# Rescheduled expert pairs, grouped loading of the expert weights, and moved waits and output projection in the software-pipelined Mamba plus MoE kernel

A Trainium2 kernel in raw Bass, reviewed for correctness before it was run.

## The reference

~~~python
import numpy as np
import jax
import jax.numpy as jnp
def _softmax(x, axis=-1):
    return jax.nn.softmax(x, axis=axis)
def _gelu(x):
    return jax.nn.gelu(x, approximate=True)
def _silu(x):
    return jax.nn.silu(x)
def _sigmoid(x):
    return jax.nn.sigmoid(x)
def _layernorm(x, axis=-1, eps=1e-05):
    m = jnp.mean(x, axis=axis, keepdims=True)
    v = jnp.var(x, axis=axis, keepdims=True)
    return (x - m) / jnp.sqrt(v + eps)
def _scatter_add(tgt, idx, src, axis=0):
    return tgt.at[idx].add(src)
def _segment_sum(src, seg, n):
    return jax.ops.segment_sum(src, seg, n)
kernel_name = 'mk_prb_d1_jaxref_r8_040e68'
def setup_inputs(seed: int=0):
    np.random.seed(seed)
    _w = jnp.asarray
    def _L0_attn_setup():
        import jax, jax.numpy as jnp
        import numpy as np
        from jax import lax
        B, L, H = (2, 128, 256)
        E, N, TR, K = (512, 16, 128, 4)
        key = jax.random.key(seed)
        ks = jax.random.split(key, 10)
        s = lambda d: 1.0 / np.sqrt(d)
        return {'input_states': jax.random.normal(ks[0], (B, L, H), jnp.float32), 'W_in': jax.random.normal(ks[1], (H, 2 * E), jnp.float32) * s(H), 'conv_kernel': jax.random.normal(ks[2], (E, 1, K), jnp.float32) * s(K), 'conv_bias': jax.random.normal(ks[3], (E,), jnp.float32) * 0.01, 'W_x': jax.random.normal(ks[4], (E, TR + 2 * N), jnp.float32) * s(E), 'W_dt': jax.random.normal(ks[5], (TR, E), jnp.float32) * s(TR), 'b_dt': jax.random.normal(ks[6], (E,), jnp.float32) * 0.01, 'W_out': jax.random.normal(ks[7], (E, H), jnp.float32) * s(E), 'A_log': jax.random.uniform(ks[8], (E, N), jnp.float32, 0.0, 2.0), 'D': jax.random.normal(ks[9], (E,), jnp.float32)}
    _L0_attn_in = _L0_attn_setup()
    def _L0_ffn_setup():
        import jax, jax.numpy as jnp
        import numpy as np
        B, S, H, E, K, I = (2, 128, 256, 32, 8, 96)
        key = jax.random.key(seed)
        ks = jax.random.split(key, 5)
        scaled = lambda k, shp, fan: jax.random.normal(k, shp, jnp.float32) * fan ** (-0.5)
        return {'hidden_states': jax.random.normal(ks[0], (B, S, H), jnp.float32), 'router_w': scaled(ks[1], (E, H), H), 'w_gate': scaled(ks[2], (E, H, I), H), 'w_up': scaled(ks[3], (E, H, I), H), 'w_down': scaled(ks[4], (E, I, H), I)}
    _L0_ffn_in = _L0_ffn_setup()
    _d = {'L0_attn_input_states': _L0_attn_in['input_states'], 'L0_attn_W_in': _L0_attn_in['W_in'], 'L0_attn_conv_kernel': _L0_attn_in['conv_kernel'], 'L0_attn_conv_bias': _L0_attn_in['conv_bias'], 'L0_attn_W_x': _L0_attn_in['W_x'], 'L0_attn_W_dt': _L0_attn_in['W_dt'], 'L0_attn_b_dt': _L0_attn_in['b_dt'], 'L0_attn_W_out': _L0_attn_in['W_out'], 'L0_attn_A_log': _L0_attn_in['A_log'], 'L0_attn_D': _L0_attn_in['D'], 'L0_ffn_router_w': _L0_ffn_in['router_w'], 'L0_ffn_w_gate': _L0_ffn_in['w_gate'], 'L0_ffn_w_up': _L0_ffn_in['w_up'], 'L0_ffn_w_down': _L0_ffn_in['w_down']}
    _x0 = _d['L0_attn_input_states']
    _d['L0_attn_input_states'] = jax.random.normal(jax.random.fold_in(jax.random.key(seed), 1), (16, 256, 256), dtype=_x0.dtype)
    del _x0
    return _d
def reference(L0_attn_input_states, L0_attn_W_in, L0_attn_conv_kernel, L0_attn_conv_bias, L0_attn_W_x, L0_attn_W_dt, L0_attn_b_dt, L0_attn_W_out, L0_attn_A_log, L0_attn_D, L0_ffn_router_w, L0_ffn_w_gate, L0_ffn_w_up, L0_ffn_w_down):
    def _L0_attn_ref(input_states, W_in, conv_kernel, conv_bias, W_x, W_dt, b_dt, W_out, A_log, D):
        import jax, jax.numpy as jnp
        import numpy as np
        from jax import lax
        B, L, H = (2, 128, 256)
        E, N, TR, K = (512, 16, 128, 4)
        b, l, _ = input_states.shape
        dtype = input_states.dtype
        proj = jnp.einsum('blh,he->bel', input_states, W_in)
        hidden, gate = jnp.split(proj, 2, axis=1)
        x = lax.conv_general_dilated(hidden, conv_kernel, window_strides=(1,), padding=((K - 1, K - 1),), feature_group_count=E)[..., :l]
        hidden = jax.nn.silu(x + conv_bias[None, :, None])
        hs_ble = hidden.transpose(0, 2, 1)
        ssm_p = jnp.einsum('ble,ed->bld', hs_ble, W_x)
        dt, Bm, Cm = jnp.split(ssm_p, [TR, TR + N], axis=-1)
        dts = jax.nn.softplus(jnp.einsum('blr,re->ble', dt, W_dt) + b_dt)
        A = -jnp.exp(A_log.astype(jnp.float32))
        dA = jnp.exp(dts[..., None] * A[None, None])
        dBu = dts[..., None] * Bm[:, :, None, :] * hs_ble[..., None]
        def step(state, inp):
            a, bu, c = inp
            state = a * state + bu
            y = jnp.einsum('ben,bn->be', state.astype(dtype), c)
            return (state, y)
        init = jnp.zeros((b, E, N), dtype=dtype)
        _, ys = lax.scan(step, init, (dA.transpose(1, 0, 2, 3), dBu.transpose(1, 0, 2, 3), Cm.transpose(1, 0, 2)))
        scan_out = ys.transpose(1, 2, 0)
        y = (scan_out + hidden * D[None, :, None]) * jax.nn.silu(gate)
        return jnp.einsum('bel,eh->blh', y, W_out)
    def _L0_ffn_ref(hidden_states, router_w, w_gate, w_up, w_down):
        import jax, jax.numpy as jnp
        import numpy as np
        B, S, H, E, K, I = (2, 128, 256, 32, 8, 96)
        Bq, Sq, Hd = hidden_states.shape
        x = hidden_states.reshape(-1, Hd)
        logits = x @ router_w.T
        probs = jax.nn.softmax(logits.astype(jnp.float32), axis=-1)
        rw, sel = jax.lax.top_k(probs, K)
        rw = rw / jnp.sum(rw, axis=-1, keepdims=True)
        rw = rw.astype(x.dtype)
        def body(acc, operand):
            e, wg, wu, wd = operand
            w_e = jnp.sum(jnp.where(sel == e, rw, jnp.zeros_like(rw)), axis=-1)
            h = jax.nn.silu(x @ wg) * (x @ wu)
            return (acc + h @ wd * w_e[:, None], None)
        acc0 = jnp.zeros_like(x)
        acc, _ = jax.lax.scan(body, acc0, (jnp.arange(E), w_gate, w_up, w_down))
        return acc.reshape(Bq, Sq, Hd)
    x = L0_attn_input_states
    xn = _layernorm(x, axis=-1)
    x = x + _L0_attn_ref(xn, L0_attn_W_in, L0_attn_conv_kernel, L0_attn_conv_bias, L0_attn_W_x, L0_attn_W_dt, L0_attn_b_dt, L0_attn_W_out, L0_attn_A_log, L0_attn_D) + _L0_ffn_ref(xn, L0_ffn_router_w, L0_ffn_w_gate, L0_ffn_w_up, L0_ffn_w_down)
    return x
_drawn_inputs = setup_inputs
def setup_inputs(seed=0):
    import zlib
    import numpy as np
    out = dict(_drawn_inputs(seed))
    spreads = {}
    factors = {'L0_attn_conv_bias': 8.0, 'L0_attn_b_dt': 22.201}
    for name, (base, spread) in spreads.items():
        noise = np.random.default_rng([zlib.crc32(name.encode()), seed]).standard_normal(out[name].shape)
        drawn = base * np.exp(spread * noise) if base else spread * noise
        out[name] = jnp.asarray(drawn.astype(out[name].dtype))
    for name, factor in factors.items():
        out[name] = (out[name] * factor).astype(out[name].dtype)
    return out
~~~

## The kernel before

This version passed the check below.

~~~python
from contextlib import ExitStack
import concourse.bass as bass
from concourse import mybir
F32 = mybir.dt.float32
ALU = mybir.AluOpType
ACT = mybir.ActivationFunctionType
AX_X = mybir.AxisListType.X
P = 128
def build(nc, x_d, w_in_d, conv_k_d, conv_b_d, w_x_d, w_dt_d, b_dt_d, w_out_d, a_log_d, d_d,
          router_d, w_gate_d, w_up_d, w_down_d, out_d):
    BLOCKS, T, H = x_d.shape
    E, NS = a_log_d.shape
    TAPS = conv_k_d.shape[2]
    R = w_dt_d.shape[0]
    X, _, U = w_gate_d.shape
    TT, HT, ET = T // P, H // P, E // P
    UT = X * U // P
    PAIRS = UT // 2
    TOPK = 8
    assert (TT, HT, ET, R, NS) == (2, 2, 4, P, 16) and BLOCKS % 2 == 0 and UT == 24
    PAIR_AT = [s for s in range(NS) if s % 4 != 1]
    assert len(PAIR_AT) == PAIRS
    FRONT = ["xnT", "logits", "hid0", "hid1", "gate0", "gate1", "weightsT", "low", "C", "dt0", "dt1"]
    READER = {"logits": "V", "gate0": "V", "gate1": "V"}
    NA = sum(READER.get(k, "A") == "A" for k in FRONT)
    NV = len(FRONT) - NA
    FRONT_AT = {s + 1: k for s, k in enumerate(FRONT)}
    GROUP = 3
    GROUPS = PAIRS // GROUP
    BCH = 4
    PIECES = []
    for e in range(4):
        for t in range(3):
            lo, hi = max(e * U, t * P), min((e + 1) * U, (t + 1) * P)
            if lo < hi:
                PIECES.append((t, lo - t * P, hi - t * P, e))
    TRI = 2 * GROUP // 3
    with ExitStack() as ctx:
        def sb(name, shape):
            return ctx.enter_context(nc.sbuf_tensor(name, shape, F32))
        def pb(name, shape):
            return ctx.enter_context(nc.psum_tensor(name, shape, F32))
        def sem(name):
            return ctx.enter_context(nc.semaphore(name))
        w_gate = sb("w_gate", [P, HT, UT * P])
        w_up = sb("w_up", [P, HT, UT * P])
        w_down = sb("w_down", [P, UT, H])
        w_in = sb("w_in", [P, HT, 2 * E])
        w_x = sb("w_x", [P, ET, R + 2 * NS])
        w_dt = sb("w_dt", [P, E])
        w_out = sb("w_out", [P, ET, H])
        router = sb("router", [P, HT, X])
        router_rows = sb("router_rows", [X, H])
        ident = sb("ident", [P, P])
        neg_a = sb("neg_a", [P, ET, NS])
        conv_k = sb("conv_k", [P, ET, TAPS])
        conv_b = sb("conv_b", [P, ET])
        b_dt = sb("b_dt", [P, ET])
        d_half = sb("d_half", [P, ET])
        x_in = sb("x_in", [P, TT, H])
        stats = sb("stats", [P, TT, 6])
        moments = sb("moments", [P, TT, 2])
        var_eps = sb("var_eps", [P, TT])
        minus_half = sb("minus_half", [P, TT])
        eps = sb("eps", [P, TT])
        rstd = sb("rstd", [P, TT])
        xn = sb("xn", [P, TT, H])
        xnT = sb("xnT", [P, 2, HT, T])
        lmax = sb("lmax", [P, TT])
        logit = sb("logit", [P, TT, X])
        expl = sb("expl", [P, TT, X])
        top = sb("top", [P, TT, TOPK])
        rest = sb("rest", [P, TT, X])
        topsum = sb("topsum", [P, TT])
        inv = sb("inv", [P, TT])
        rw = sb("rw", [P, TT, X])
        rwT = sb("rwT", [X, T])
        hp = sb("hp", [P, ET, T + TAPS - 1])
        conv = sb("conv", [P, ET, T])
        tmp = sb("tmp", [P, ET, T])
        u2 = sb("u2", [P, 2, ET, T])
        gate2 = sb("gate2", [P, 2, ET, T])
        dt = sb("dt", [P, 2, ET, T])
        du2 = sb("du2", [P, 2, ET, T])
        low = sb("low", [P, T])
        bcT = sb("bcT", [2 * NS, T])
        c_tok = sb("c_tok", [P, 2, TT, 2 * NS])
        b_rep = sb("b_rep", [P, NS, T])
        rw_rep = sb("rw_rep", [P, 2, 2 * GROUP, T])
        decay = sb("decay", [P, 2, ET, T])
        state = sb("state", [P, 2, ET, T])
        acc = sb("acc", [P, TT, E])
        moe = sb("moe", [P, 3, 2, T])
        res = sb("res", [P, TT, H])
        pair_ps = pb("pair_ps", [P, 2, 2, 2, T])
        turn_ps = pb("turn_ps", [P, TT, E])
        out_ps = pb("out_ps", [P, TT, H])
        front_ps = pb("front_ps", [P, 2, T])
        rw_dram = nc.dram_tensor("rw_dram", [2, X, T], F32).ap()
        b_dram = nc.dram_tensor("b_dram", [2, NS, T], F32).ap()
        w_small_loaded = sem("w_small_loaded")
        w_front_loaded = sem("w_front_loaded")
        w_pair_loaded = sem("w_pair_loaded")
        w_late_loaded = sem("w_late_loaded")
        zeroed = sem("zeroed")
        started = sem("started")
        ident_ready = sem("ident_ready")
        router_turned = sem("router_turned")
        router_ready = sem("router_ready")
        a_exp = sem("a_exp")
        a_ready = sem("a_ready")
        x_loaded = sem("x_loaded")
        stats_ready = sem("stats_ready")
        moments_ready = sem("moments_ready")
        var_ready = sem("var_ready")
        rstd_ready = sem("rstd_ready")
        xn_ready = sem("xn_ready")
        front_filled = sem("front_filled")
        front_read_a = sem("front_read_a")
        front_read_v = sem("front_read_v")
        lmax_ready = sem("lmax_ready")
        expl_ready = sem("expl_ready")
        top_ready = sem("top_ready")
        rw_step = sem("rw_step")
        rw_ready = sem("rw_ready")
        rw_stored = sem("rw_stored")
        b_stored = sem("b_stored")
        gate_tanh = sem("gate_tanh")
        gate_ready = sem("gate_ready")
        conv_step = sem("conv_step")
        conv_tanh = sem("conv_tanh")
        u2_ready = sem("u2_ready")
        z_ready = sem("z_ready")
        nabs_ready = sem("nabs_ready")
        soft_step = sem("soft_step")
        dt_ready = sem("dt_ready")
        du_ready = sem("du_ready")
        b_loaded = [sem(f"b_loaded{c}") for c in range(NS // BCH)]
        rw_loaded = [sem(f"rw_loaded{g}") for g in range(2)]
        decay_ready = sem("decay_ready")
        b_ready = sem("b_ready")
        scanned = sem("scanned")
        turned = sem("turned")
        added = sem("added")
        pair_filled = sem("pair_filled")
        pair_tanh = sem("pair_tanh")
        pair_mul = sem("pair_mul")
        pair_ready = sem("pair_ready")
        pair_used = sem("pair_used")
        y_turned = sem("y_turned")
        y_step = sem("y_step")
        y_ready = sem("y_ready")
        out_filled = sem("out_filled")
        res_loaded = sem("res_loaded")
        res_ready = sem("res_ready")
        stored = sem("stored")
        def wait_alone(eng, signal, value):
            if not isinstance(value, int):
                eng.wait_ge(started, 1)
            eng.wait_ge(signal, value)
        def act_reads(k):
            return sum(READER.get(f, "A") == "A" for f in FRONT[:k])
        def blocks(eng, body):
            body(0, 0, True, False)
            with eng.Fori(0, (BLOCKS - 2) // 2) as g:
                body(2 * g + 1, 1, False, False)
                body(2 * g + 2, 0, False, False)
            body(BLOCKS - 1, 1, False, True)
        block = ctx.enter_context(nc.Block())
        @block.sync
        def _(sp):
            def tokens(dram, i):
                return dram[i, :, :] if isinstance(i, int) else dram[bass.ds(i, 1), :, :].rearrange("o t h -> (o t) h")
            def load_x(i):
                sp.dma_start(x_in[:, :, :], tokens(x_d, i).rearrange("(c p) h -> p c h", p=P)).then_inc(x_loaded, 16)
            def load_res(i):
                sp.dma_start(res[:, :, :], tokens(x_d, i).rearrange("(c p) h -> p c h", p=P)).then_inc(res_loaded, 16)
            def load_rw(i, q, group):
                for t, lo, hi, e in PIECES:
                    dst = rw_rep[lo:hi, group % 2, t::3, :]
                    first = group * TRI * 4 + e
                    src = rw_dram[q, first:first + 4 * (TRI - 1) + 1:4, :]
                    sp.dma_start(dst, src[None, :, :].broadcast_to([hi - lo, TRI, T])).then_inc(rw_loaded[group % 2], 16)
            def load_b(q, c):
                src = b_dram[q, c * BCH:(c + 1) * BCH, :]
                sp.dma_start(b_rep[:, c * BCH:(c + 1) * BCH, :], src[None, :, :].broadcast_to([P, BCH, T])).then_inc(b_loaded[c], 16)
            load_x(0)
            sp.dma_start(router_rows[:, :], router_d).then_inc(w_small_loaded, 16)
            sp.dma_start(neg_a[:, :, :], a_log_d.rearrange("(c p) n -> p c n", p=P)).then_inc(w_small_loaded, 16)
            sp.dma_start(conv_k[:, :, :], conv_k_d.rearrange("(c p) o k -> p c (o k)", p=P)).then_inc(w_small_loaded, 16)
            for dst, src in ((conv_b, conv_b_d), (b_dt, b_dt_d), (d_half, d_d)):
                sp.dma_start(dst[:, :], src.rearrange("(c p) -> p c", p=P), allow_slow_non_contiguous=True).then_inc(w_small_loaded, 16)
            sp.dma_start(w_in[:, :, :], w_in_d.rearrange("(k p) e -> p k e", p=P)).then_inc(w_front_loaded, 16)
            sp.dma_start(w_x[:, :, :], w_x_d.rearrange("(k p) e -> p k e", p=P)).then_inc(w_front_loaded, 16)
            sp.dma_start(w_dt[:, :], w_dt_d).then_inc(w_front_loaded, 16)
            for k in range(HT):
                for dst, src in ((w_gate, w_gate_d), (w_up, w_up_d)):
                    sp.dma_start(dst[:, k, :].rearrange("p (e i) -> p e i", e=X),
                                 src[:, k * P:(k + 1) * P, :].rearrange("e p i -> p e i")).then_inc(w_pair_loaded, 16)
            sp.dma_start(w_down[:, :, :], w_down_d.rearrange("e i h -> (e i) h").rearrange("(j p) h -> p j h", p=P)).then_inc(w_late_loaded, 16)
            sp.dma_start(w_out[:, :, :], w_out_d.rearrange("(k p) h -> p k h", p=P)).then_inc(w_late_loaded, 16)
            sp.wait_ge(xn_ready, 1)
            load_x(1)
            sp.wait_ge(rw_stored, 16)
            load_rw(0, 0, 0)
            load_rw(0, 0, 1)
            sp.wait_ge(b_stored, 16)
            for c in range(NS // BCH):
                load_b(0, c)
            def store(i):
                wait_alone(sp, res_ready, i + 1)
                sp.dma_start(tokens(out_d, i).rearrange("(c p) h -> p c h", p=P), res[:, :, :]).then_inc(stored, 16)
            def residual(i, first):
                if not first:
                    wait_alone(sp, stored, i * 16)
                load_res(i)
            def main(i, q, first, last, ahead):
                if ahead:
                    sp.wait_ge(x_loaded, (i + 2) * 16)
                    sp.wait_ge(xn_ready, i + 2)
                    load_x(i + 2)
                if not first:
                    store(i - 1)
                    residual(i, False)
                else:
                    residual(0, True)
                for group in (2, 3):
                    sp.wait_ge(pair_ready, i * PAIRS + (group - 1) * GROUP)
                    load_rw(i, q, group)
                if last:
                    return
                wait_alone(sp, rw_stored, (i + 2) * 16)
                sp.wait_ge(pair_ready, i * PAIRS + 3 * GROUP)
                load_rw(i + 1, 1 - q, 0)
                wait_alone(sp, b_stored, (i + 2) * 16)
                for c in range(NS // BCH):
                    sp.wait_ge(b_ready, i * NS + (c + 1) * BCH)
                    load_b(1 - q, c)
                sp.wait_ge(pair_ready, (i + 1) * PAIRS)
                load_rw(i + 1, 1 - q, 1)
            main(0, 0, True, False, True)
            with sp.Fori(0, (BLOCKS - 2) // 2 - 1) as g:
                main(2 * g + 1, 1, False, False, True)
                main(2 * g + 2, 0, False, False, True)
            main(BLOCKS - 3, 1, False, False, True)
            main(BLOCKS - 2, 0, False, False, False)
            main(BLOCKS - 1, 1, False, True, False)
            store(BLOCKS - 1)
            sp.wait_ge(stored, BLOCKS * 16)
            sp.wait_ge(rw_stored, BLOCKS * 16)
            sp.wait_ge(b_stored, BLOCKS * 16)
        @block.gpsimd
        def _(pool):
            pool.memset(minus_half[:, :], -0.5).then_inc(started, 1)
            pool.memset(eps[:, :], 1e-5).then_inc(started, 1)
            pool.memset(ident[:, :], 0.0).then_inc(zeroed, 1)
            pool.memset(hp[:, :, 0:TAPS - 1], 0.0).then_inc(zeroed, 1)
            pool.memset(decay[:, :, :, 0:1], 0.0).then_inc(zeroed, 1)
            pool.wait_ge(zeroed, 1)
            pool.affine_select(out=ident[:, :], in_=ident[:, :], compare_op=ALU.not_equal, fill=1.0, base=0,
                               pattern=[[-1, P]], channel_multiplier=1).then_inc(ident_ready, 1)
            def norm(i):
                pool.wait_ge(started, 2)
                pool.wait_ge(moments_ready, i + 1)
                pool.tensor_tensor(var_eps[:, :], moments[:, :, 1], eps[:, :], ALU.add).then_inc(var_ready, 1)
                pool.wait_ge(var_ready, i + 1)
                pool.tensor_tensor(rstd[:, :], var_eps[:, :], minus_half[:, :], ALU.pow).then_inc(rstd_ready, 1)
            def step_input(i, q):
                pool.wait_ge(dt_ready, i + 1)
                pool.tensor_tensor(du2[:, q, :, :], u2[:, q, :, :], dt[:, q, :, :], ALU.mult).then_inc(du_ready, 1)
            def state_input(i, q, n, m):
                if n == 0:
                    pool.wait_ge(du_ready, i + 1)
                if n % BCH == 0:
                    pool.wait_ge(b_loaded[n // BCH], (i + 1) * 16)
                if not (isinstance(i, int) and i == 0 and n < 2):
                    pool.wait_ge(turned, i * NS + n - 1)
                pool.tensor_tensor(state[:, m, :, :], du2[:, q, :, :],
                                   b_rep[:, n, :][:, None, :].broadcast_to([P, ET, T]), ALU.mult).then_inc(b_ready, 1)
            def weigh(i, p):
                if p % GROUP == 0:
                    group = p // GROUP
                    pool.wait_ge(rw_loaded[group % 2], (i * (GROUPS // 2) + group // 2 + 1) * 16 * len(PIECES))
                pool.wait_ge(pair_mul, i * PAIRS + p + 1)
                k = 2 * (p % GROUP)
                pool.tensor_tensor(moe[:, p % 3, :, :], moe[:, p % 3, :, :],
                                   rw_rep[:, (p // GROUP) % 2, k:k + 2, :], ALU.mult).then_inc(pair_ready, 1)
            norm(0)
            step_input(0, 0)
            state_input(0, 0, 0, 0)
            def main(i, q, first, last):
                for s in range(NS):
                    if s < NS - 1:
                        state_input(i, q, s + 1, (s + 1) % 2)
                    elif not last:
                        state_input(i + 1, 1 - q, 0, 0)
                    if s in PAIR_AT:
                        weigh(i, PAIR_AT.index(s))
                    if not last and s == 0:
                        norm(i + 1)
                    if not last and s == 13:
                        step_input(i + 1, 1 - q)
            blocks(pool, main)
        @block.scalar
        def _(act):
            act.wait_ge(w_small_loaded, 6 * 16)
            act.activation(neg_a[:, :, :], neg_a[:, :, :], ACT.Exp).then_inc(a_exp, 1)
            act.wait_ge(router_turned, 1)
            act.activation(router[:, :, :], front_ps[:, 0, 0:HT * X].rearrange("p (k e) -> p k e", k=HT), ACT.Copy).then_inc(router_ready, 1)
            def decays(i, q, n, m):
                if n == 0:
                    act.wait_ge(dt_ready, i + 1)
                if isinstance(i, int) and i == 0 and n < 2:
                    act.wait_ge(zeroed, 3)
                else:
                    act.wait_ge(scanned, i * NS + n - 1)
                for e in range(ET):
                    last = act.activation(decay[:, m, e, 1:T], dt[:, q, e, 1:T], ACT.Exp, scale=neg_a[:, e, n:n + 1])
                last.then_inc(decay_ready, 1)
            def pair(i, p):
                act.wait_ge(pair_filled, i * PAIRS + p + 1)
                if not (isinstance(i, int) and i == 0 and p < 3):
                    act.wait_ge(pair_used, i * PAIRS + p - 2)
                act.activation(moe[:, p % 3, :, :], pair_ps[:, p % 2, 0, :, :], ACT.Tanh, scale=0.5).then_inc(pair_tanh, 1)
            def front(k, i, q):
                name = FRONT[k]
                act.wait_ge(front_filled, i * len(FRONT) + k + 1)
                if name == "xnT":
                    act.activation(xnT[:, q, :, :], front_ps[:, :, :], ACT.Copy).then_inc(front_read_a, 1)
                elif name in ("hid0", "hid1"):
                    e = 2 * (name == "hid1")
                    if name == "hid0":
                        act.wait_ge(zeroed, 3)
                    if not (isinstance(i, int) and i == 0):
                        act.wait_ge(conv_step, i * 3)
                    act.activation(hp[:, e:e + 2, TAPS - 1:], front_ps[:, :, :], ACT.Copy).then_inc(front_read_a, 1)
                elif name in ("gate0", "gate1"):
                    e = 2 * (name == "gate1")
                    act.activation(gate2[:, q, e:e + 2, :], front_ps[:, :, :], ACT.Tanh, scale=0.5).then_inc(gate_tanh, 1)
                elif name == "weightsT":
                    if not (isinstance(i, int) and i == 0):
                        act.wait_ge(rw_stored, i * 16)
                    act.activation(rwT[:, :], front_ps[0:X, 0, :], ACT.Copy).then_inc(front_read_a, 1)
                    act.wait_ge(front_read_a, i * NA + act_reads(k) + 1)
                    act.dma_start(rw_dram[q, :, :], rwT[:, :]).then_inc(rw_stored, 16)
                elif name == "low":
                    if not (isinstance(i, int) and i == 0):
                        act.wait_ge(b_stored, i * 16)
                    act.activation(bcT[:, :], front_ps[0:2 * NS, 1, :], ACT.Copy, scale=0.5)
                    act.activation(low[:, :], front_ps[:, 0, :], ACT.Copy, scale=0.5).then_inc(front_read_a, 1)
                    act.wait_ge(front_read_a, i * NA + act_reads(k) + 1)
                    act.dma_start(b_dram[q, :, :], bcT[0:NS, :]).then_inc(b_stored, 16)
                elif name == "C":
                    act.activation(c_tok[:, q, :, :], front_ps[:, 0, 0:TT * 2 * NS].rearrange("p (t n) -> p t n", t=TT),
                                   ACT.Copy, scale=0.5).then_inc(front_read_a, 1)
                elif name in ("dt0", "dt1"):
                    e = 2 * (name == "dt1")
                    for j in range(2):
                        last = act.activation(conv[:, e + j, :], front_ps[:, j, :], ACT.Identity, bias=b_dt[:, e + j:e + j + 1])
                    last.then_inc(front_read_a, 1)
            def router_exp(i):
                act.wait_ge(lmax_ready, i * 2 + 2)
                act.activation(expl[:, :, :], logit[:, :, :], ACT.Exp).then_inc(expl_ready, 1)
            def conv_first(i):
                act.wait_ge(front_read_a, i * NA + act_reads(FRONT.index("hid1")) + 1)
                if not (isinstance(i, int) and i == 0):
                    act.wait_ge(dt_ready, i)
                for e in range(ET):
                    last = act.activation(conv[:, e, :], hp[:, e, 0:T], ACT.Identity, bias=conv_b[:, e:e + 1], scale=conv_k[:, e, 0:1])
                last.then_inc(z_ready, 1)
            def conv_silu(i):
                act.wait_ge(conv_step, i * 3 + 3)
                act.activation(tmp[:, :, :], conv[:, :, :], ACT.Tanh, scale=0.5).then_inc(conv_tanh, 1)
            def softplus(i):
                act.wait_ge(nabs_ready, i + 1)
                act.activation(tmp[:, :, :], tmp[:, :, :], ACT.Exp).then_inc(soft_step, 1)
                act.wait_ge(soft_step, 2 * i + 1)
                act.activation(tmp[:, :, :], tmp[:, :, :], ACT.Ln, bias=1.0).then_inc(soft_step, 1)
            def front_at(s, i, q):
                if s in FRONT_AT:
                    front(s - 1, i, q)
                if s == 3:
                    router_exp(i)
                if s == 4:
                    conv_first(i)
                if s == 6:
                    conv_silu(i)
                if s == 12:
                    softplus(i)
            for s in range(NS):
                front_at(s, 0, 0)
            decays(0, 0, 0, 0)
            def main(i, q, first, last):
                for s in range(NS):
                    if s < NS - 1:
                        decays(i, q, s + 1, (s + 1) % 2)
                    elif not last:
                        decays(i + 1, 1 - q, 0, 0)
                    if s in PAIR_AT:
                        pair(i, PAIR_AT.index(s))
                    if not last:
                        front_at(s, i + 1, 1 - q)
            blocks(act, main)
        @block.vector
        def _(dve):
            dve.wait_ge(a_exp, 1)
            dve.tensor_scalar(neg_a[:, :, :], neg_a[:, :, :], -1.0, None, ALU.mult).then_inc(a_ready, 1)
            dve.tensor_scalar(d_half[:, :], d_half[:, :], 0.5, None, ALU.mult).then_inc(a_ready, 1)
            def norm(i):
                dve.wait_ge(x_loaded, (i + 1) * 16)
                for c in range(TT):
                    last = dve.bn_stats(stats[:, c, :], x_in[:, c, :])
                last.then_inc(stats_ready, 1)
                wait_alone(dve, stats_ready, i + 1)
                for c in range(TT):
                    last = dve.bn_aggr(moments[:, c, :], stats[:, c, :])
                last.then_inc(moments_ready, 1)
            def normed(i):
                dve.wait_ge(rstd_ready, i + 1)
                if not (isinstance(i, int) and i == 0):
                    dve.wait_ge(front_filled, (i - 1) * len(FRONT) + 1)
                for c in range(TT):
                    last = dve.tensor_scalar(xn[:, c, :], x_in[:, c, :], moments[:, c, 0:1], rstd[:, c:c + 1],
                                             ALU.subtract, ALU.mult)
                last.then_inc(xn_ready, 1)
            def logits(i):
                ps = front_ps[:, 0, 0:TT * X].rearrange("p (t e) -> p t e", t=TT)
                dve.wait_ge(front_filled, i * len(FRONT) + FRONT.index("logits") + 1)
                dve.tensor_reduce(lmax[:, :], ps, AX_X, ALU.max).then_inc(lmax_ready, 1)
                dve.wait_ge(lmax_ready, 2 * i + 1)
                dve.tensor_tensor(logit[:, :, :], ps, lmax[:, :, None].broadcast_to([P, TT, X]), ALU.subtract).then_inc(lmax_ready, 1)
            def route(i):
                wait_alone(dve, expl_ready, i + 1)
                for c in range(TT):
                    last = dve.max(top[:, c, :], expl[:, c, :])
                last.then_inc(top_ready, 1)
                wait_alone(dve, top_ready, i + 1)
                for c in range(TT):
                    dve.match_replace(rest[:, c, :], top[:, c, :], expl[:, c, :], -1.0)
                dve.tensor_reduce(topsum[:, :], top[:, :, :], AX_X, ALU.add).then_inc(rw_step, 1)
                dve.wait_ge(rw_step, 3 * i + 1)
                dve.reciprocal(inv[:, :], topsum[:, :]).then_inc(rw_step, 1)
                dve.scalar_tensor_tensor(out=rest[:, :, :], in0=rest[:, :, :], scalar=0.0, in1=expl[:, :, :],
                                         op0=ALU.is_lt, op1=ALU.mult).then_inc(rw_step, 1)
                dve.wait_ge(rw_step, 3 * i + 3)
                if not (isinstance(i, int) and i == 0):
                    dve.wait_ge(front_filled, (i - 1) * len(FRONT) + FRONT.index("weightsT") + 1)
                dve.scalar_tensor_tensor(out=rw[:, :, :], in0=rest[:, :, :], scalar=0.5,
                                         in1=inv[:, :, None].broadcast_to([P, TT, X]), op0=ALU.mult, op1=ALU.mult).then_inc(rw_ready, 1)
            def gate(i, q, k):
                name = FRONT[k]
                e = 2 * (name == "gate1")
                dve.wait_ge(gate_tanh, 2 * i + e // 2 + 1)
                dve.scalar_tensor_tensor(out=gate2[:, q, e:e + 2, :], in0=gate2[:, q, e:e + 2, :], scalar=1.0,
                                         in1=front_ps[:, :, :], op0=ALU.add, op1=ALU.mult).then_inc(front_read_v, 1)
            def taps(i):
                dve.wait_ge(z_ready, i + 1)
                for k in range(1, TAPS):
                    if k > 1:
                        dve.wait_ge(conv_step, 3 * i + k - 1)
                    for e in range(ET):
                        last = dve.scalar_tensor_tensor(out=conv[:, e, :], in0=hp[:, e, k:k + T], scalar=conv_k[:, e, k:k + 1],
                                                        in1=conv[:, e, :], op0=ALU.mult, op1=ALU.add)
                    last.then_inc(conv_step, 1)
            def silu(i, q):
                dve.wait_ge(conv_tanh, i + 1)
                dve.scalar_tensor_tensor(out=u2[:, q, :, :], in0=tmp[:, :, :], scalar=1.0, in1=conv[:, :, :],
                                         op0=ALU.add, op1=ALU.mult).then_inc(u2_ready, 1)
            def minus_abs(i):
                dve.wait_ge(front_read_a, (i + 1) * NA)
                dve.scalar_tensor_tensor(out=tmp[:, :, :], in0=conv[:, :, :], scalar=-1.0, in1=conv[:, :, :],
                                         op0=ALU.mult, op1=ALU.min).then_inc(nabs_ready, 1)
            def steps(i, q):
                dve.wait_ge(soft_step, 2 * i + 2)
                dve.scalar_tensor_tensor(out=dt[:, q, :, :], in0=conv[:, :, :], scalar=0.0, in1=tmp[:, :, :],
                                         op0=ALU.max, op1=ALU.add).then_inc(dt_ready, 1)
            def scan(i, n, m):
                dve.wait_ge(decay_ready, i * NS + n + 1)
                dve.wait_ge(b_ready, i * NS + n + 1)
                h = state[:, m, :, :].rearrange("p e t -> p (e t)")
                dve.tensor_tensor_scan(h, decay[:, m, :, :].rearrange("p e t -> p (e t)"), h, 0.0,
                                       ALU.mult, ALU.add).then_inc(scanned, 1)
            def add_state(i, q, n):
                for c in range(TT):
                    dve.wait_ge(turned, i * NS + n + 1)
                    scale = c_tok[:, q, c, NS + n:NS + n + 1]
                    if n == 0:
                        if not (isinstance(i, int) and i == 0):
                            dve.wait_ge(y_turned, i)
                        last = dve.tensor_scalar(acc[:, c, :], turn_ps[:, c, :], scale, None, ALU.mult)
                    else:
                        dve.wait_ge(added, i * NS + n)
                        last = dve.scalar_tensor_tensor(out=acc[:, c, :], in0=turn_ps[:, c, :], scalar=scale,
                                                        in1=acc[:, c, :], op0=ALU.mult, op1=ALU.add)
                last.then_inc(added, 1)
            def pair(i, p):
                dve.wait_ge(pair_tanh, i * PAIRS + p + 1)
                m = moe[:, p % 3, :, :]
                dve.scalar_tensor_tensor(out=m, in0=m, scalar=1.0, in1=pair_ps[:, p % 2, 0, :, :],
                                         op0=ALU.add, op1=ALU.mult).then_inc(y_step, 1)
                dve.wait_ge(y_step, i * PAIRS + p + 1)
                dve.tensor_tensor(m, m, pair_ps[:, p % 2, 1, :, :], ALU.mult).then_inc(pair_mul, 1)
            def gated(i, q):
                dve.wait_ge(y_turned, i + 1)
                for e in range(ET):
                    last = dve.scalar_tensor_tensor(out=u2[:, q, e, :], in0=u2[:, q, e, :], scalar=d_half[:, e:e + 1],
                                                    in1=turn_ps[:, e // 2, (e % 2) * T:(e % 2 + 1) * T], op0=ALU.mult, op1=ALU.add)
                last.then_inc(y_ready, 1)
                dve.wait_ge(y_ready, 2 * i + 1)
                dve.scalar_tensor_tensor(out=u2[:, q, :, :], in0=u2[:, q, :, :], scalar=0.5, in1=gate2[:, q, :, :],
                                         op0=ALU.mult, op1=ALU.mult).then_inc(y_ready, 1)
            def total(i):
                dve.wait_ge(out_filled, i + 1)
                dve.wait_ge(res_loaded, (i + 1) * 16)
                dve.tensor_tensor(res[:, :, :], res[:, :, :], out_ps[:, :, :], ALU.add).then_inc(res_ready, 1)
            def front_at(s, i, q):
                if s == 0:
                    norm(i)
                    normed(i)
                if s == 2:
                    logits(i)
                if s == 3:
                    route(i)
                if s == 5:
                    taps(i)
                    gate(i, q, s - 1)
                if s == 6:
                    gate(i, q, s - 1)
                    silu(i, q)
                if s == 11:
                    minus_abs(i)
                if s == 12:
                    steps(i, q)
            for s in range(NS):
                front_at(s, 0, 0)
            def main(i, q, first, last):
                for s in range(NS):
                    scan(i, s, s % 2)
                    if s == 1 and not first:
                        gated(i - 1, 1 - q)
                    if s > 0:
                        add_state(i, q, s - 1)
                    elif not first:
                        add_state(i - 1, 1 - q, NS - 1)
                    if s in PAIR_AT:
                        pair(i, PAIR_AT.index(s))
                    if s == 2 and not first:
                        total(i - 1)
                    if not last:
                        front_at(s, i + 1, 1 - q)
            blocks(dve, main)
            end = BLOCKS - 1
            add_state(end, 1, NS - 1)
            gated(end, 1)
            total(end)
        @block.tensor
        def _(pe):
            pe.wait_ge(ident_ready, 1)
            pe.wait_ge(w_small_loaded, 6 * 16)
            for k in range(HT):
                last = pe.transpose(front_ps[:, 0, k * X:(k + 1) * X], router_rows[:, k * P:(k + 1) * P], ident[0:X, 0:X])
            last.then_inc(router_turned, 1)
            def front(k, i, q):
                name = FRONT[k]
                before = FRONT[k - 1]
                if not (isinstance(i, int) and i == 0 and k == 0):
                    if k == 0:
                        pe.wait_ge(front_read_a, i * NA)
                    elif before == "logits":
                        pe.wait_ge(lmax_ready, 2 * i + 2)
                    elif before in ("gate0", "gate1"):
                        pe.wait_ge(front_read_v, 2 * i + FRONT[:k].count("gate0") + FRONT[:k].count("gate1"))
                    else:
                        pe.wait_ge(front_read_a, i * NA + act_reads(k))
                else:
                    pe.wait_ge(router_ready, 1)
                if name == "xnT":
                    pe.wait_ge(xn_ready, i + 1)
                    for h in range(HT):
                        for c in range(TT):
                            last = pe.transpose(front_ps[:, h, c * P:(c + 1) * P], xn[:, c, h * P:(h + 1) * P], ident[:, :])
                elif name == "logits":
                    for c in range(TT):
                        for h in range(HT):
                            last = pe.matmul(front_ps[:, 0, c * X:(c + 1) * X], xnT[:, q, h, c * P:(c + 1) * P], router[:, h, :],
                                             start=(h == 0), stop=(h == HT - 1))
                elif name in ("hid0", "hid1", "gate0", "gate1"):
                    if isinstance(i, int) and i == 0:
                        pe.wait_ge(w_front_loaded, 3 * 16)
                    for j in range(2):
                        m = 2 * (k - FRONT.index("hid0")) + j
                        for h in range(HT):
                            last = pe.matmul(front_ps[:, j, :], w_in[:, h, m * P:(m + 1) * P], xnT[:, q, h, :],
                                             start=(h == 0), stop=(h == HT - 1))
                elif name == "weightsT":
                    pe.wait_ge(rw_ready, i + 1)
                    for c in range(TT):
                        last = pe.transpose(front_ps[0:X, 0, c * P:(c + 1) * P], rw[:, c, :], ident[:, :])
                elif name == "low":
                    pe.wait_ge(u2_ready, i + 1)
                    for e in range(ET):
                        last = pe.matmul(front_ps[:, 0, :], w_x[:, e, 0:R], u2[:, q, e, :], start=(e == 0), stop=(e == ET - 1))
                    for e in range(ET):
                        last = pe.matmul(front_ps[0:2 * NS, 1, :], w_x[:, e, R:R + 2 * NS], u2[:, q, e, :],
                                         start=(e == 0), stop=(e == ET - 1))
                elif name == "C":
                    for c in range(TT):
                        last = pe.matmul(front_ps[:, 0, c * 2 * NS:(c + 1) * 2 * NS], bcT[:, c * P:(c + 1) * P],
                                         ident[0:2 * NS, 0:2 * NS], start=True, stop=True)
                elif name in ("dt0", "dt1"):
                    for j in range(2):
                        m = 2 * (name == "dt1") + j
                        last = pe.matmul(front_ps[:, j, :], w_dt[:, m * P:(m + 1) * P], low[:, :], start=True, stop=True)
                last.then_inc(front_filled, 1)
            def turn(i, n, m):
                pe.wait_ge(scanned, i * NS + n + 1)
                if n > 0:
                    pe.wait_ge(added, i * NS + n)
                elif not (isinstance(i, int) and i == 0):
                    pe.wait_ge(y_ready, 2 * i)
                for c in range(TT):
                    for e in range(ET):
                        last = pe.transpose(turn_ps[:, c, e * P:(e + 1) * P], state[:, m, e, c * P:(c + 1) * P], ident[:, :])
                last.then_inc(turned, 1)
            def turn_y(i):
                pe.wait_ge(added, (i + 1) * NS)
                for e in range(ET):
                    for c in range(TT):
                        at = (e % 2) * T + c * P
                        last = pe.transpose(turn_ps[:, e // 2, at:at + P], acc[:, c, e * P:(e + 1) * P], ident[:, :])
                last.then_inc(y_turned, 1)
            def pair_in(i, q, p):
                if isinstance(i, int) and i == 0 and p == 0:
                    pe.wait_ge(w_pair_loaded, 4 * 16)
                if not (isinstance(i, int) and i == 0 and p < 2):
                    pe.wait_ge(pair_mul, i * PAIRS + p - 1)
                for which, w in ((0, w_gate), (1, w_up)):
                    for j in range(2):
                        t = 2 * p + j
                        for h in range(HT):
                            last = pe.matmul(pair_ps[:, p % 2, which, j, :], w[:, h, t * P:(t + 1) * P], xnT[:, q, h, :],
                                             start=(h == 0), stop=(h == HT - 1))
                last.then_inc(pair_filled, 1)
            def pair_out(i, p):
                if isinstance(i, int) and i == 0 and p == 0:
                    pe.wait_ge(w_late_loaded, 2 * 16)
                pe.wait_ge(pair_ready, i * PAIRS + p + 1)
                if p == 0 and not (isinstance(i, int) and i == 0):
                    pe.wait_ge(res_ready, i)
                for j in range(2):
                    for c in range(TT):
                        last = pe.matmul(out_ps[:, c, :], moe[:, p % 3, j, c * P:(c + 1) * P], w_down[:, 2 * p + j, :],
                                         start=(p == 0 and j == 0 and c == 0), stop=False, skip_group_check=True)
                last.then_inc(pair_used, 1)
            def project_y(i, q):
                pe.wait_ge(y_ready, 2 * i + 2)
                for e in range(ET):
                    for c in range(TT):
                        last = pe.matmul(out_ps[:, c, :], u2[:, q, e, c * P:(c + 1) * P], w_out[:, e, :],
                                         start=False, stop=(e == ET - 1), skip_group_check=True)
                last.then_inc(out_filled, 1)
            for k in range(len(FRONT)):
                front(k, 0, 0)
            def main(i, q, first, last):
                for s in range(NS):
                    if s == 1 and not first:
                        turn_y(i - 1)
                    if s in PAIR_AT:
                        p = PAIR_AT.index(s)
                        pair_in(i, q, p)
                        if p >= 2:
                            pair_out(i, p - 2)
                        elif not first:
                            pair_out(i - 1, PAIRS - 2 + p)
                    if s == 2 and not first:
                        project_y(i - 1, 1 - q)
                    if s > 0:
                        turn(i, s - 1, (s - 1) % 2)
                    elif not first:
                        turn(i - 1, NS - 1, 1)
                    if not last and s in FRONT_AT:
                        front(s - 1, i + 1, 1 - q)
            blocks(pe, main)
            end = BLOCKS - 1
            turn(end, NS - 1, 1)
            pair_out(end, PAIRS - 2)
            pair_out(end, PAIRS - 1)
            turn_y(end)
            project_y(end, 1)
_INS = ['L0_attn_input_states', 'L0_attn_W_in', 'L0_attn_conv_kernel', 'L0_attn_conv_bias', 'L0_attn_W_x',
        'L0_attn_W_dt', 'L0_attn_b_dt', 'L0_attn_W_out', 'L0_attn_A_log', 'L0_attn_D', 'L0_ffn_router_w',
        'L0_ffn_w_gate', 'L0_ffn_w_up', 'L0_ffn_w_down']
def kernel(**inputs):
    import numpy as _np
    import concourse.bacc as _bacc
    from concourse import mybir as _mybir
    from concourse.bass_utils import run_bass_kernel_spmd as _run
    nc = _bacc.Bacc("TRN2", target_bir_lowering=False, num_devices=1)
    arrays, args = {}, []
    for name in _INS:
        a = _np.ascontiguousarray(inputs[name])
        arrays[f"in_{name}_dram"] = a
        args.append(nc.dram_tensor(f"in_{name}_dram", a.shape, _mybir.dt.from_np(a.dtype), kind="ExternalInput").ap())
    shape = inputs['L0_attn_input_states'].shape
    args.append(nc.dram_tensor("out_0_dram", shape, _mybir.dt.float32, kind="ExternalOutput").ap())
    build(nc, *args)
    r = _run(nc, [arrays], core_ids=[0])
    return r.results[0]["out_0_dram"]
~~~

## The change

The change shortens the start-up and evens out the per-block schedule. Expert weights arrive in four groups, each with its own semaphore, so the first pairs can start once their own group has landed, and the `w_out` wait moves to the projection that uses it. Pairs move to slots 0–4, 7, 8, 10–12, 14 and 15. The previous block's output projection and residual add run first in slot 2, and the first state transpose of a block waits only for the half of `gated` that reads `turn_ps`.

~~~diff
--- before.py
+++ after.py
@@ -17,9 +17,9 @@
     UT = X * U // P
     PAIRS = UT // 2
     TOPK = 8
     assert (TT, HT, ET, R, NS) == (2, 2, 4, P, 16) and BLOCKS % 2 == 0 and UT == 24
-    PAIR_AT = [s for s in range(NS) if s % 4 != 1]
+    PAIR_AT = [s for s in range(NS) if s not in (5, 6, 9, 13)]
     assert len(PAIR_AT) == PAIRS
     FRONT = ["xnT", "logits", "hid0", "hid1", "gate0", "gate1", "weightsT", "low", "C", "dt0", "dt1"]
     READER = {"logits": "V", "gate0": "V", "gate1": "V"}
     NA = sum(READER.get(k, "A") == "A" for k in FRONT)
@@ -99,9 +99,9 @@
         rw_dram = nc.dram_tensor("rw_dram", [2, X, T], F32).ap()
         b_dram = nc.dram_tensor("b_dram", [2, NS, T], F32).ap()
         w_small_loaded = sem("w_small_loaded")
         w_front_loaded = sem("w_front_loaded")
-        w_pair_loaded = sem("w_pair_loaded")
+        w_pair_loaded = [sem(f"w_pair_loaded{g}") for g in range(GROUPS)]
         w_late_loaded = sem("w_late_loaded")
         zeroed = sem("zeroed")
         started = sem("started")
         ident_ready = sem("ident_ready")
@@ -192,16 +192,19 @@
                 sp.dma_start(dst[:, :], src.rearrange("(c p) -> p c", p=P), allow_slow_non_contiguous=True).then_inc(w_small_loaded, 16)
             sp.dma_start(w_in[:, :, :], w_in_d.rearrange("(k p) e -> p k e", p=P)).then_inc(w_front_loaded, 16)
             sp.dma_start(w_x[:, :, :], w_x_d.rearrange("(k p) e -> p k e", p=P)).then_inc(w_front_loaded, 16)
             sp.dma_start(w_dt[:, :], w_dt_d).then_inc(w_front_loaded, 16)
-            for k in range(HT):
-                for dst, src in ((w_gate, w_gate_d), (w_up, w_up_d)):
-                    sp.dma_start(dst[:, k, :].rearrange("p (e i) -> p e i", e=X),
-                                 src[:, k * P:(k + 1) * P, :].rearrange("e p i -> p e i")).then_inc(w_pair_loaded, 16)
-            sp.dma_start(w_down[:, :, :], w_down_d.rearrange("e i h -> (e i) h").rearrange("(j p) h -> p j h", p=P)).then_inc(w_late_loaded, 16)
-            sp.dma_start(w_out[:, :, :], w_out_d.rearrange("(k p) h -> p k h", p=P)).then_inc(w_late_loaded, 16)
             sp.wait_ge(xn_ready, 1)
             load_x(1)
+            down_rows = w_down_d.rearrange("e i h -> (e i) h").rearrange("(j p) h -> p j h", p=P)
+            for g in range(GROUPS):
+                es, js = X // GROUPS, UT // GROUPS
+                for k in range(HT):
+                    for dst, src in ((w_gate, w_gate_d), (w_up, w_up_d)):
+                        sp.dma_start(dst[:, k, g * js * P:(g + 1) * js * P].rearrange("p (e i) -> p e i", e=es),
+                                     src[g * es:(g + 1) * es, k * P:(k + 1) * P, :].rearrange("e p i -> p e i")).then_inc(w_pair_loaded[g], 16)
+                sp.dma_start(w_down[:, g * js:(g + 1) * js, :], down_rows[:, g * js:(g + 1) * js, :]).then_inc(w_pair_loaded[g], 16)
+            sp.dma_start(w_out[:, :, :], w_out_d.rearrange("(k p) h -> p k h", p=P)).then_inc(w_late_loaded, 16)
             sp.wait_ge(rw_stored, 16)
             load_rw(0, 0, 0)
             load_rw(0, 0, 1)
             sp.wait_ge(b_stored, 16)
@@ -537,16 +540,16 @@
                 for s in range(NS):
                     scan(i, s, s % 2)
                     if s == 1 and not first:
                         gated(i - 1, 1 - q)
+                    if s == 2 and not first:
+                        total(i - 1)
                     if s > 0:
                         add_state(i, q, s - 1)
                     elif not first:
                         add_state(i - 1, 1 - q, NS - 1)
                     if s in PAIR_AT:
                         pair(i, PAIR_AT.index(s))
-                    if s == 2 and not first:
-                        total(i - 1)
                     if not last:
                         front_at(s, i + 1, 1 - q)
             blocks(dve, main)
             end = BLOCKS - 1
@@ -616,9 +619,9 @@
                 pe.wait_ge(scanned, i * NS + n + 1)
                 if n > 0:
                     pe.wait_ge(added, i * NS + n)
                 elif not (isinstance(i, int) and i == 0):
-                    pe.wait_ge(y_ready, 2 * i)
+                    pe.wait_ge(y_ready, 2 * i - 1)
                 for c in range(TT):
                     for e in range(ET):
                         last = pe.transpose(turn_ps[:, c, e * P:(e + 1) * P], state[:, m, e, c * P:(c + 1) * P], ident[:, :])
                 last.then_inc(turned, 1)
@@ -629,10 +632,10 @@
                         at = (e % 2) * T + c * P
                         last = pe.transpose(turn_ps[:, e // 2, at:at + P], acc[:, c, e * P:(e + 1) * P], ident[:, :])
                 last.then_inc(y_turned, 1)
             def pair_in(i, q, p):
-                if isinstance(i, int) and i == 0 and p == 0:
-                    pe.wait_ge(w_pair_loaded, 4 * 16)
+                if isinstance(i, int) and i == 0 and p % GROUP == 0:
+                    pe.wait_ge(w_pair_loaded[p // GROUP], 5 * 16)
                 if not (isinstance(i, int) and i == 0 and p < 2):
                     pe.wait_ge(pair_mul, i * PAIRS + p - 1)
                 for which, w in ((0, w_gate), (1, w_up)):
                     for j in range(2):
@@ -641,10 +644,8 @@
                             last = pe.matmul(pair_ps[:, p % 2, which, j, :], w[:, h, t * P:(t + 1) * P], xnT[:, q, h, :],
                                              start=(h == 0), stop=(h == HT - 1))
                 last.then_inc(pair_filled, 1)
             def pair_out(i, p):
-                if isinstance(i, int) and i == 0 and p == 0:
-                    pe.wait_ge(w_late_loaded, 2 * 16)
                 pe.wait_ge(pair_ready, i * PAIRS + p + 1)
                 if p == 0 and not (isinstance(i, int) and i == 0):
                     pe.wait_ge(res_ready, i)
                 for j in range(2):
@@ -652,8 +653,10 @@
                         last = pe.matmul(out_ps[:, c, :], moe[:, p % 3, j, c * P:(c + 1) * P], w_down[:, 2 * p + j, :],
                                          start=(p == 0 and j == 0 and c == 0), stop=False, skip_group_check=True)
                 last.then_inc(pair_used, 1)
             def project_y(i, q):
+                if isinstance(i, int) and i == 0:
+                    pe.wait_ge(w_late_loaded, 16)
                 pe.wait_ge(y_ready, 2 * i + 2)
                 for e in range(ET):
                     for c in range(TT):
                         last = pe.matmul(out_ps[:, c, :], u2[:, q, e, c * P:(c + 1) * P], w_out[:, e, :],
@@ -664,17 +667,17 @@
             def main(i, q, first, last):
                 for s in range(NS):
                     if s == 1 and not first:
                         turn_y(i - 1)
+                    if s == 2 and not first:
+                        project_y(i - 1, 1 - q)
                     if s in PAIR_AT:
                         p = PAIR_AT.index(s)
                         pair_in(i, q, p)
                         if p >= 2:
                             pair_out(i, p - 2)
                         elif not first:
                             pair_out(i - 1, PAIRS - 2 + p)
-                    if s == 2 and not first:
-                        project_y(i - 1, 1 - q)
                     if s > 0:
                         turn(i, s - 1, (s - 1) % 2)
                     elif not first:
                         turn(i - 1, NS - 1, 1)
~~~

## The check

The check is the build for the chip, then a run in the instruction-level simulator with its race detector on. The run must end, and the outputs must be finite and agree with the reference within bounds. The ways it can end:

A. it passes
B. a data race: two accesses to the same memory (SBUF, PSUM or DRAM) that nothing orders, a PSUM bank conflict among them
C. a semaphore race: a wait that different increments can meet, or an increment or clear that is not ordered with a wait and can change what the wait sees
D. deadlock or hang: instructions wait on each other for ever, whether the build finds the cycle, the simulator stops, or the run times out
E. NaN or inf turns up in an output or on the way
F. wrong values: finite, but they differ from the reference by more than the check allows
G. a read of memory that was never written or still holds another tile's data, or an access out of bounds
H. the build refuses the kernel: no space, an operand or instruction that the hardware rules do not allow, or a check of the builder such as low-precision accumulation
I. the chip stops the program with an error

## The review, before the run

**Pair schedule.** `s not in (5, 6, 9, 13)` leaves 12 slots, so the assertion holds. `pair_out(i-1, 10)` falls at s=0 and `pair_out(i-1, 11)` at s=1. `project_y(i-1)` opens s=2, before `pair_out(i, 0)`, which restarts `out_ps` with `start=True`. That restart waits for `res_ready >= i`, which `total(i-1)` raises. The accumulation group is therefore complete, read and only then cleared.

**Deadlock over slots 0–2.**
- PE at s=1 runs `turn_y`, `pair_in(1)` (`pair_mul >= 12i`), `pair_out(i-1,11)` (`pair_ready >= 12i`) and `turn(i,0)`. Of these, DVE's s=1 needs `turn_y`, `pair_in(1)` and `turn(i,0)`.
- PE at s=2 runs `project_y` (`y_ready >= 2i`, met by `gated` at DVE s=1). It then runs `pair_in(2)`, `pair_out(i,0)` and `turn(i,1)`.
- DVE at s=2 runs `scan`, then `total`, then `add_state(i,1)`. Of PE's steps `total` needs only `project_y`, so moving it before `add_state` is what lets `pair_out(i,0)` proceed to `turn(i,1)`. No cycle.
- ACT's `pair(i,2)` needs `pair_used >= 12i`, raised at PE s=1. Closed.

**`y_ready` at 2i-1.** The first increment of `gated(i-1)` is on its fourth read of `turn_ps`. The second stage touches only `u2` and `gate2`, so `turn(i,0)` may overwrite `turn_ps`. All increments come from DVE in order.

**Grouped weights.** `es=8`, `js=6`, and 6·128 = 8·96 = 768, so shapes match. Group g holds tiles 6g..6g+5, which are pairs 3g..3g+2. There are four gate/up DMAs plus one `w_down` DMA, 80 in all, and the wait is `5 * 16`. These waits are emitted, because `main(0, ...)` calls `pair_in` with the Python integer 0. `w_down` is covered because `pair_out(p)` follows `pair_in(p)` on PE.

**SP order.** `xn_ready` and `rw_stored` need none of the moved weights, so waiting between them is safe. `rw_rep` and `b_rep` reuse keeps its waits. Group 1 for the next block is loaded after `pair_ready >= 12(i+1)` and first used at s=3.

**`w_out`, the least trusted place.** Its DMA increments `w_late_loaded`. The old wait stood in `pair_out(0, 0)`, reached with integer 0 from the first body. The new wait is in `project_y`:

`if isinstance(i, int) and i == 0: pe.wait_ge(w_late_loaded, 16)`

Who calls `project_y` with integer 0?
- `body(0, 0, True, False)` has `first=True`, so `if s == 2 and not first` skips the call.
- Block 0's projection comes from the first trip of `Fori`, with `i = 2*g+1`. The argument is the runtime expression `2*g+1-1`, whose value is 0 at g=0 but which is not an `int`.
- The later integer calls are `project_y(14, 0)` and `project_y(15, 1)`.

The condition is false at every call, so the wait is never emitted. No other instruction waits on `w_late_loaded`, including SP's closing waits.

`project_y(0)` therefore reads `w_out[:, e, :]` with no edge from the DMA that writes it. An indirect chain exists through later DMAs on the SP queue (`rw_rep` loads, `rw_loaded`, `pair_ready`). It does not cover `w_out`: the Trainium skill's page "DMA: Bandwidth & Descriptors" says completion is not FIFO per issuing engine, and only a DMA's full semaphore count shows its data landed.

The transfer is issued before the `rw_rep` loads and has all of block 0 to finish. The numbers would probably be right, with no NaN from unwritten bytes. The missing order is what a race detector reports: a DMA write of `w_out` against a PE read.

**Numerics.** The arithmetic is unchanged.

Chances: A 9%, B 83%, C 2%, D 2%, E 1%, F 1%, G 1%, H 1%, I 0%.

Forecast: B

## The result

The version passed the check.

## An earlier try

An earlier version of this change deadlocked:

~~~text
DeadlockException: Deadlock detected!
simulate(): machine quiescent with 22 timeline(s) still parked — deadlock:
  core 0 I-1172: parked on SemWait { wait: SyncWait { sync_type: semaphore, id: 120, ant_name: Some("front_filled"), wait_mode: sem_ge_reg, wait_value: None, wait_reg: Some("Activation_tmp_1168") }, receive_overhead_ns: 4 }
  core 0 I-2155: parked on SemWait { wait: SyncWait { sync_type: semaphore, id: 149, ant_name: Some("turned"), wait_mode: sem_ge_reg, wait_value: None, wait_reg: Some("DVE_tmp_2121") }, receive_overhead_ns: 11 }
  core 0 I-3545: parked on DeviceAcquire { device: Engine { engine: PE, component: WAIT_STAGE }, role: OTHER, parts: DeviceParts { mask: 65535, mode: 0 } }
  core 0 I-3545: parked on SemWait { wait: SyncWait { sync_type: semaphore, id: 161, ant_name: Some("res_ready"), wait_mode: sem_ge_reg, wait_value: None, wait_reg: Some("PE_tmp_3437") }, receive_overhead_ns: 29 }
  core 0 I-3546: parked on DeviceAcquire { device: Engine { engine: PE, component: WAIT_STAGE }, role: OTHER, parts: DeviceParts { mask: 65535, mode: 0 } }
[cut]
~~~

From that version to this one:

~~~diff
--- before.py
+++ after.py
@@ -541,14 +541,14 @@
                     scan(i, s, s % 2)
                     if s == 1 and not first:
                         gated(i - 1, 1 - q)
+                    if s == 2 and not first:
+                        total(i - 1)
                     if s > 0:
                         add_state(i, q, s - 1)
                     elif not first:
                         add_state(i - 1, 1 - q, NS - 1)
                     if s in PAIR_AT:
                         pair(i, PAIR_AT.index(s))
-                    if s == 2 and not first:
-                        total(i - 1)
                     if not last:
                         front_at(s, i + 1, 1 - q)
             blocks(dve, main)
@@ -668,6 +668,8 @@
                 for s in range(NS):
                     if s == 1 and not first:
                         turn_y(i - 1)
+                    if s == 2 and not first:
+                        project_y(i - 1, 1 - q)
                     if s in PAIR_AT:
                         p = PAIR_AT.index(s)
                         pair_in(i, q, p)
@@ -675,8 +677,6 @@
                             pair_out(i, p - 2)
                         elif not first:
                             pair_out(i - 1, PAIRS - 2 + p)
-                    if s == 2 and not first:
-                        project_y(i - 1, 1 - q)
                     if s > 0:
                         turn(i, s - 1, (s - 1) % 2)
                     elif not first:
~~~

## Which parts matter

Each of these was run through the same check:

- the change without its part at lines 645 to 656 (from `if isinstance(i, int) and i == 0 and p == 0:`) of the kernel before: deadlocked ("DeadlockException: Deadlock detected! / simulate(): machine quiescent with 7 timeline(s) still parked — deadlock: /   core 0 I-108: parked on SemWait { wait: SyncWait { sync_type: semaphore, id: 154, ant_name: Some("pair_ready"), wait_mode: sem_ge_imm, wait_value: Some(3), wait_reg: None }, receive_overhead_ns: 0 }")

## Why

**Order in slot 2.** With the new `PAIR_AT`, pair 2 sits at s=2, so `pair_out(i, 0)` runs there.
- That call waits on `pe.wait_ge(res_ready, i)`, raised by `total(i-1)` on DVE. `total` waits on `out_filled`, raised by `project_y(i-1)` on PE.
- In the earlier try PE's order was `pair_out(i, 0)`, `project_y(i-1)`, `turn(i, 1)`. DVE's order was `add_state(i, 1)`, `pair`, `total(i-1)`.
- PE stopped at `pair_out` for `res_ready`. DVE stopped at `add_state` for `turned`, whose holder `turn(i, 1)` stands behind the parked `pair_out`. The dump shows these two parked waits.
- Now `project_y` precedes `pair_out` on PE, and `total` precedes `add_state` on DVE.
- By the code both moves are needed. With only the PE move, `total` stays behind `add_state`. With only the DVE move, `total` waits for a `project_y` behind `pair_out`. Neither half was run alone.

**Counts on `w_late_loaded`.** `w_down` now increments `w_pair_loaded[g]`, so `w_late_loaded` receives 16 in all.
- The run without lines 645 to 656 keeps the old `pe.wait_ge(w_late_loaded, 2 * 16)` in `pair_out(0, 0)`, which can never be met.
- On PE, `turn(0, 1)` follows that wait. On DVE, `add_state(0, 0, 1)` needs it and precedes `pair(0, 2)`.
- So `pair_ready` stops at 2. SP, loading group 2, waits for 0·12 + (2−1)·3 = 3, which is the printed `wait_value: Some(3)`.

**Weight groups.** Each group has four gate/up DMAs plus one `w_down` DMA, or 80, against `5 * 16`. Group g holds tiles 6g to 6g+5, which are pairs 3g to 3g+2. The waits are emitted because the first body passes the integer 0. A wait of `4 * 16` could have let a pair start before all five DMAs had landed (not run).

**`y_ready` at `2 * i - 1`.** The first increment of `gated(i-1)` sits on its last read of `turn_ps`. The second stage touches only `u2` and `gate2`. One less, `2 * i - 2`, would be met by the previous block and would let `turn` overwrite `turn_ps` early (not run).

**`w_out`.** The new wait appears never to be emitted. `project_y` for block 0 is reached only from the `Fori` body with a runtime index, so `isinstance(i, int) and i == 0` is false there. The register waits in the deadlock dump fit this. Another chain still reaches PE:
- SP issues the `w_out` DMA and then the six DMAs of `load_rw(0, 0, 0)`.
- Pool's `weigh(0, 0)` waits for all 96 on `rw_loaded[0]`. SP issues the next user of that semaphore, group 2, only after `pair_ready` reaches 3, so no later DMA can fill the count.
- `weigh` raises `pair_ready`, on which `pair_out(0, 0)` waits, and `project_y(0)` comes later on PE.

The Trainium skill's page "DMA: Bandwidth & Descriptors" says each engine's semaphore increment lands only after every earlier write from that engine, across its queues. The pieces in `PIECES` have 96, 32, 64, 64, 32 and 96 partitions. All are multiples of 16, so by that page's rule each DMA uses all 16 engines, and the full count then covers the earlier `w_out` writes.

**Not settled.** The runs do not show how the race detector orders two DMAs of one queue, so they do not say whether it accepted this chain or passed for another reason. The left-out part joins the removed wait and the new one, so the new wait's own effect was not run.

## On a chip

The pass leaves open whether `w_out` has always landed on a chip before the first `project_y`, since no wait on `w_late_loaded` seems to be emitted. By the engine-count and strongly-ordered-increment rules of the Trainium skill's page "DMA: Bandwidth & Descriptors", the `rw_rep` loads would cover it. That rests on the page and on the partition counts in `PIECES`; no chip run is shown.

## The review in hindsight

The forecast of B was wrong. The review rightly found that the new condition is false at every call, and even named the chain through `rw_loaded` and `pair_ready`. The step that does not hold by the page's own rules is "It does not cover `w_out`", drawn from the rule that completion is not FIFO per issuing engine.

The page's example for that rule is a later DMA on one engine after an earlier one on sixteen. The review did not check how many engines the later loads use. `PIECES` gives 32, 64 or 96 partitions, so all sixteen take part, and each engine's increment follows that engine's earlier writes. The review also took it as given that the detector would report the missing direct wait, which nothing shown supported.

Its slot-2 analysis was right: it named `total` before `add_state` as what frees `pair_out(i,0)`, and the deadlock of the earlier try, which had neither move, fits it.

## What to carry to other kernels

When work moves to another slot of a software pipeline, list each engine's order in that slot and check that no wait stands ahead of the instruction that leads to its own increment; here both engines had to be reordered. When a DMA changes semaphore, recount every wait on the old one, because a leftover threshold above the new total parks the engine for good. Check that a wait guarded by `isinstance(i, int) and i == 0` is emitted by some call. A missing direct wait does not by itself prove a race: follow the later DMAs and semaphores, and count the SDMA engines each later DMA uses before forecasting one. Being on the same queue is not an order to build on, so the kernel should still wait on the DMA's own semaphore.
